# A change to a kernel

A Trainium2 kernel in raw Bass. Each change is traced through the code before it is run; then its result is given, and at the end why.

## The inputs

From the reference program:

~~~python
kernel_name = 'mk_gnn_resnorm_d4_gnn_r64_02f18a'
~~~

The reference program's inputs, by name, type and shape:

~~~text
x: float32 [100000, 64]
src: int32 [50000]
dst: int32 [50000]
edge_attr_32: float32 [50000, 32]
edge_attr_64: float32 [50000, 64]
edge_type_10: int32 [50000]
L0_gnn_W1: float32 [64, 128]
L0_gnn_b1: float32 [128]
L0_gnn_W2: float32 [128, 64]
L0_gnn_b2: float32 [64]
L1_gnn_W_out: float32 [64, 64]
L1_gnn_b_out: float32 [64]
L1_gnn_attn_w: float32 [128]
L1_gnn_res_W: float32 [64, 64]
L1_gnn_res_b: float32 [64]
L2_gnn_relation_weight: float32 [10, 64, 64]
L2_gnn_res_fc_w: float32 [64, 64]
L2_gnn_res_fc2_w: float32 [64, 64]
L3_gnn_mW1: float32 [160, 128]
L3_gnn_mb1: float32 [128]
L3_gnn_mW2: float32 [128, 64]
L3_gnn_mb2: float32 [64]
L3_gnn_uW1: float32 [128, 128]
L3_gnn_ub1: float32 [128]
L3_gnn_uW2: float32 [128, 64]
L3_gnn_ub2: float32 [64]
~~~

## The kernel

This version passes the check below. Parts that the changes do not touch are left out, as marked.

~~~python
from contextlib import ExitStack
import concourse.bass as bass
from concourse import mybir
F32 = mybir.dt.float32
BF16 = mybir.dt.bfloat16
I32 = mybir.dt.int32
F16 = mybir.dt.float16
ALU = mybir.AluOpType
ACT = mybir.ActivationFunctionType
AX_X = mybir.AxisListType.X
P = 128
NODES = 100000
# ... lines 13 to 20 left out
BLOCKS = 98
# ... lines 22 to 40 left out
AHEAD = 6
# ... lines 42 to 49 left out
    def done(self, n):
        return self.part(n, self.step)
# ... lines 52 to 58 left out
    def done(self, n):
        return self.of.part(n, self.k)
# ... lines 61 to 66 left out
    def done(self, n):
        return self.base[n % self.depth] + self.step * (n // self.depth + 1)
# ... lines 69 to 103 left out
def over_turns(*stages):
    for turn in range(max(lag + blocks for _, lag, blocks in stages)):
        for stage, lag, blocks in stages:
            if 0 <= turn - lag < blocks:
                stage(turn - lag)
# ... lines 109 to 111 left out
def build(nc, ctx, ins, out):
# ... lines 113 to 712 left out
    class Nodes:
        def __init__(self, c, layer, fed_by=None):
# ... lines 715 to 746 left out
            if layer != "attention":
                self.projected, self.bent = sig.get("n_projected"), sig.get("n_bent")
# ... lines 749 to 785 left out
        def turn(self, pe, n):
# ... lines 787 to 794 left out
            for q in range(ROWS // 2):
                if self.fed_by is None:
                    pair = self.rows[:, n % AHEAD, 2 * q:2 * q + 2, :].rearrange("p j d -> p (j d)")
                else:
                    pair = self.fed_by.res[:, n % 4, 2 * q:2 * q + 2, :].rearrange("p j d -> p (j d)")
                last = nc.tensor.transpose(self.turned_t[:, q * P:(q + 1) * P], pair, ident[:, :])
            last.then_inc(self.turned[n], 1)
        def project(self, pe, n):
            pe.wait_ge(self.copied[n], self.copied.done(n))
            if n >= 1:
                pe.wait_ge(self.bent[n - 1], self.bent.done(n - 1))
# ... lines 806 to 814 left out
        def convolve(self, pe, n):
            pe.wait_ge(self.bent[n], self.bent.done(n))
# ... lines 817 to 823 left out
        def sum_up(self, pe, n):
# ... lines 825 to 828 left out
            else:
                pe.wait_ge(self.bent[n], self.bent.done(n))
# ... lines 831 to 835 left out
            def pair(q):
                return slice(q * P, (q + 1) * P)
            if self.gcn:
                nc.tensor.matmul(to[:, :], ones3[:, :], b2_wide[:, :, :].rearrange("k j d -> k (j d)"), start=False, stop=False,
                                 skip_group_check=True)
                for q in range(ROWS // 2):
                    last = nc.tensor.matmul(to[:, pair(q)], rows_s[:, pair(q)], cen_pair[:, :, :].rearrange("k j d -> k (j d)"),
                                            start=False, stop=True, skip_group_check=True)
            else:
# ... lines 845 to 848 left out
                for q in range(ROWS // 2):
                    if self.layer == "attention":
                        last = nc.tensor.matmul(to[:, pair(q)], rows_s[:, pair(q)], res_pair[:, :, :].rearrange("k j d -> k (j d)"),
                                                start=False, stop=True, skip_group_check=True)
                        continue
                    if self.layer == "relations":
                        nc.tensor.matmul(to[:, pair(q)], rows_s[:, pair(q)], slope_pair[:, :, :].rearrange("k j d -> k (j d)"),
                                         start=(q == 0), stop=False, skip_group_check=True)
                        last = nc.tensor.matmul(to[:, pair(q)], hidden[:, pair(q)], bent_pair[:, :, :].rearrange("k j d -> k (j d)"),
                                                start=False, stop=True, skip_group_check=True)
                        continue
                    nc.tensor.matmul(to[:, pair(q)], rows_s[:, pair(q)], cen_pair[:, :, 0:D], start=False, stop=False,
                                     skip_group_check=True)
                    for odd in range(2):
                        last = nc.tensor.matmul(to[:, q * P + odd * D:q * P + odd * D + D], hidden[:, odd, pair(q)], u_w2_cen[:, :],
# ... lines 864 to 875 left out
        def bend(self, act, n):
# ... lines 877 to 883 left out
            if self.mlp:
                nc.scalar.activation(self.hidden[:, n % 2], self.hidden_t[:, :, :], ACT.Relu,
                                     bias=(b1_col if self.gcn else u_b1)[:, 0:1]).then_inc(self.bent[n], 1)
            else:
                nc.scalar.activation(self.hidden[:, n % 2, :], self.hidden_t[:, :], ACT.Relu).then_inc(self.bent[n], 1)
# ... lines 889 to 909 left out
        def powers(self, dve, n):
# ... lines 911 to 928 left out
    def own_phase():
        with ExitStack() as c:
# ... lines 931 to 939 left out
            with nc.Block() as block:
                @block.gpsimd
                def _(pool):
                    def gather(n):
# ... lines 944 to 954 left out
                    over_turns((gather, 0, BLOCKS))
                @block.sync
                def _(sp):
# ... lines 958 to 971 left out
                    over_turns((store_fed, AHEAD + FED_LAG + 2, BLOCKS), (store, AHEAD + 4, BLOCKS), (store_own, AHEAD + 1, BLOCKS), (load, 0, BLOCKS),
# ... lines 973 to 979 left out
                def _(pe):
# ... lines 981 to 992 left out
                    over_turns((sum_up, 3, BLOCKS), (convolve, 2, BLOCKS), (project, 1, BLOCKS), (turn, 0, BLOCKS),
                               (sum_fed, FED_LAG + 1, BLOCKS), (turn_fed, FED_LAG, BLOCKS))
                @block.scalar
                def _(act):
# ... lines 997 to 1013 left out
                    over_turns((squares, 3, BLOCKS), (roots, 3, BLOCKS), (bend, 1, BLOCKS), (copy, 0, BLOCKS), (widen, 0, BLOCKS),
                               (squares_fed, FED_LAG + 1, BLOCKS), (copy_fed, FED_LAG, BLOCKS), (roots_fed, FED_LAG + 1, BLOCKS))
                @block.vector
                def _(dve):
# ... lines 1018 to 1034 left out
                    def powers(n):
                        nodes.powers(dve, n)
# ... lines 1037 to 1040 left out
                    def powers_fed(n):
                        fed.powers(dve, n)
# ... lines 1043 to 1046 left out
                    over_turns((powers, 3, BLOCKS), (invert, 3, BLOCKS), (scale_rows, 3, BLOCKS), (copy_conv, 2, BLOCKS),
# ... lines 1048 to 1050 left out
    class SlotNorm:
# ... lines 1052 to 1075 left out
        def powers(self, dve, n):
# ... lines 1077 to 1130 left out
    def first_conv_phase():
        with ExitStack() as c:
# ... lines 1133 to 1150 left out
            projected, bent, convolved = sig.get("projected"), sig.get("bent"), sig.get("convolved")
            conv_made, terms_made = sig.get("conv_made"), sig.get("terms_made")
            zeros_set = sem("a_zeros_set")
            with nc.Block() as block:
                @block.gpsimd
                def _(pool):
                    def gather(n):
# ... lines 1158 to 1168 left out
                    over_turns((gather, 0, BLOCKS))
                @block.sync
                def _(sp):
# ... lines 1172 to 1196 left out
                    over_turns((store_nodes, 7, BLOCKS), (store, 7, BLOCKS), (load, 0, BLOCKS), (load_nodes, 0, BLOCKS), (load_rooted, 3, BLOCKS),
# ... lines 1198 to 1203 left out
                def _(pe):
# ... lines 1205 to 1212 left out
                    def project(n):
                        pe.wait_ge(root_in[n // GROUP], root_in.done(n // GROUP))
                        if n >= 1:
                            pe.wait_ge(bent[n - 1], bent.done(n - 1))
# ... lines 1217 to 1219 left out
                    def convolve(n):
                        pe.wait_ge(bent[n], bent.done(n))
# ... lines 1222 to 1232 left out
                    over_turns((sum_nodes, 2, BLOCKS), (convolve, 3, BLOCKS), (project_nodes, 1, BLOCKS), (turn, 1, BLOCKS),
                               (turn_nodes, 0, BLOCKS), (project, 2, BLOCKS))
                @block.scalar
                def _(act):
                    def bend(n):
# ... lines 1238 to 1240 left out
                        nc.scalar.activation(hidden[:, n % 2, :], hidden_t[:, :], ACT.Relu).then_inc(bent[n], 1)
# ... lines 1242 to 1249 left out
                    over_turns((bend, 3, BLOCKS), (squares_nodes, 2, BLOCKS), (roots_nodes, 2, BLOCKS), (bend_nodes, 1, BLOCKS),
                               (copy_nodes, 0, BLOCKS))
                @block.vector
                def _(dve):
# ... lines 1254 to 1285 left out
                    def powers_nodes(n):
                        nodes.powers(dve, n)
# ... lines 1288 to 1291 left out
                    over_turns((powers_nodes, 2, BLOCKS), (scale_conv, 3, BLOCKS), (add_terms, 3, BLOCKS), (invert_nodes, 2, BLOCKS),
                               (scale_nodes, 2, BLOCKS), (sum_up, 1, BLOCKS), (scale, 0, BLOCKS))
            sig.end_phase()
    def second_conv_phase():
        with ExitStack() as c:
# ... lines 1297 to 1309 left out
            with nc.Block() as block:
                @block.gpsimd
                def _(pool):
                    def gather(n):
# ... lines 1314 to 1323 left out
                    over_turns((gather, 0, BLOCKS))
                @block.sync
                def _(sp):
# ... lines 1327 to 1344 left out
                    over_turns((store_nodes, 7, BLOCKS), (store, 7, BLOCKS), (load, 0, BLOCKS), (load_nodes, 0, BLOCKS),
# ... lines 1346 to 1349 left out
                def _(pe):
# ... lines 1351 to 1377 left out
                    over_turns((sum_nodes, 2, BLOCKS), (add_up, 2, BLOCKS), (project_nodes, 1, BLOCKS), (turn, 1, BLOCKS),
                               (turn_nodes, 0, BLOCKS))
                @block.scalar
                def _(act):
# ... lines 1382 to 1393 left out
                    over_turns((squares_nodes, 2, BLOCKS), (squares, 2, BLOCKS), (roots_nodes, 2, BLOCKS), (roots, 2, BLOCKS),
                               (bend_nodes, 1, BLOCKS), (copy_nodes, 0, BLOCKS))
                @block.vector
                def _(dve):
# ... lines 1398 to 1407 left out
                    def powers(n):
                        norm.powers(dve, n)
# ... lines 1410 to 1417 left out
                    def powers_nodes(n):
                        nodes.powers(dve, n)
# ... lines 1420 to 1423 left out
                    over_turns((powers_nodes, 2, BLOCKS), (powers, 2, BLOCKS), (ease, 2, BLOCKS), (invert_nodes, 2, BLOCKS),
                               (scale_nodes, 2, BLOCKS), (invert, 2, BLOCKS), (mask, 2, BLOCKS), (scale, 2, BLOCKS), (sum_up, 1, BLOCKS))
            sig.end_phase()
    class Softmax:
        def __init__(self, c, chunk, back, many_shares):
# ... lines 1429 to 1453 left out
            self.scored = sig.get("f_scored", 1, n)
# ... lines 1455 to 1505 left out
        def keep(self, act, c, func, bias):
            act.wait_ge(self.scored[c], self.scored.done(c))
# ... lines 1508 to 1667 left out
    def attention_phase():
        X = CHUNK + 11
        RING, SCANS = X + 4, X + 4
        with ExitStack() as c:
# ... lines 1672 to 1685 left out
            with nc.Block() as block:
                @block.gpsimd
                def _(pool):
                    def gather(n):
# ... lines 1690 to 1700 left out
                    over_turns((gather, 0, BLOCKS))
                @block.sync
                def _(sp):
# ... lines 1704 to 1721 left out
                    over_turns((load, 0, BLOCKS), (load_soft, 0, BLOCKS), soft.after(11, soft.store_betas, sp), (load_betas, X, BLOCKS),
# ... lines 1723 to 1725 left out
                def _(pe):
# ... lines 1727 to 1737 left out
                    def match(n):
# ... lines 1739 to 1744 left out
                        if n % CHUNK == CHUNK - 1:
# ... lines 1746 to 1750 left out
                            last.then_inc(soft.scored[k], 1)
# ... lines 1752 to 1767 left out
                    over_turns((turn, 1, BLOCKS + X), (add_up, X + 2, BLOCKS), (match, 2, BLOCKS),
# ... lines 1769 to 1772 left out
                def _(act):
# ... lines 1774 to 1779 left out
                    over_turns((roots, X + 3, BLOCKS), (squares, X + 2, BLOCKS),
                               soft.after(3, keep_chunk, act), soft.after(7, soft.weigh, act))
                @block.vector
                def _(dve):
# ... lines 1784 to 1809 left out
                        nc.vector.tensor_tensor_scan(scan[k, n % SCANS, :], keep[k, n % 4, :], rows_t[n % 2][k, :], carry,
                                                     ALU.mult, ALU.add).then_inc(scanned[n], 1)
                    def powers(n):
                        norm.powers(dve, n)
                    def match_source(n):
                        dve.wait_ge(gathered[n], gathered.done(n))
                        if n >= 2:
                            dve.wait_ge(score_kept[n - 2], score_kept.done(n - 2))
                        nc.vector.tensor_tensor(matched[:, n % 2], got[:, n % RING],
                                                source_row[:, :].unsqueeze(1).to_broadcast([P, TILES, D]), ALU.mult).then_inc(source_matched[n], 1)
                    def keep_score(n):
                        dve.wait_ge(source_matched[n], source_matched.done(n))
                        if n // CHUNK - 2 >= 0:
                            dve.wait_ge(soft.scored[n // CHUNK - 2], soft.scored.done(n // CHUNK - 2))
                        nc.vector.tensor_reduce(source_score[:, (n // CHUNK) % 2, :, n % CHUNK], matched[:, n % 2], AX_X,
                                                ALU.add).then_inc(score_kept[n], 1)
                    def invert(n):
                        norm.invert(dve, n)
                    def mask(n):
                        norm.mask(dve, n, is_last[:, cols_of(n)])
                    def scale(n):
                        norm.scale_rows(dve, n)
                    over_turns((invert, X + 3, BLOCKS), (weigh, X, BLOCKS), (sum_up, 1, BLOCKS + X), (match_source, 1, BLOCKS), (mask, X + 3, BLOCKS),
                               (scale, X + 3, BLOCKS), (powers, X + 2, BLOCKS), (keep_score, 1, BLOCKS),
                               soft.after(4, soft.raise_rows, dve), soft.after(5, soft.run_peaks, dve),
                               soft.after(6, soft.enter_peaks, dve), soft.after(6, soft.raise_all, dve), soft.after(6, soft.soften, dve),
                               soft.after(8, soft.sum_rows, dve), soft.after(9, soft.copy_fades, dve),
                               soft.after(9, soft.run_totals, dve), soft.after(10, soft.enter_totals, dve),
                               soft.after(10, soft.sum_all, dve), soft.after(10, soft.share_out, dve))
            sig.end_phase()
    def relation_phase():
        CH = 7
        X = CH + 8
        RING, SCANS = X + 4, X + 6
        with ExitStack() as c:
            soft = Softmax(c, CH, True, False)
            norm = SlotNorm(c, sums=1)
            got = sb(c, "r_got", [P, RING, TILES, D])
            rows = sb(c, "r_rows", [P, 3, TILES, P])
            keep = sb(c, "r_keep", [P, 3, EDGE_BLOCK])
            scan = sb(c, "r_scan", [P, SCANS, EDGE_BLOCK])
            masked = sb(c, "r_masked", [P, 2, PAIRS, EDGE_BLOCK])
            half = sb(c, "r_half", [P, 3, EDGE_BLOCK], BF16)
            pick = sb(c, "r_pick", [P, 4, EDGE_BLOCK], BF16)
            feats = sb(c, "r_feats", [P, 3, TILES, 2, D])
            picked = sb(c, "r_picked", [P, 2, EDGE_BLOCK])
            bent = sb(c, "r_bent", [P, 2, EDGE_BLOCK])
            pair = sb(c, "r_pair", [P, 2, EDGE_BLOCK])
            flipped = sb(c, "r_flipped", [P, 2, EDGE_BLOCK])
            mixed = sb(c, "r_mixed", [P, 2, EDGE_BLOCK])
            plain = sb(c, "r_plain", [P, EDGE_BLOCK])
            leaky = sb(c, "r_leaky", [P, 2, EDGE_BLOCK])
            rows_t = pb(c, "r_rows_t", [P, EDGE_BLOCK])
            both_t = pb(c, "r_both_t", [P, EDGE_BLOCK])
            source_t = pb(c, "r_source_t", [P, EDGE_BLOCK])
            own_t = pb(c, "r_own_t", [P, EDGE_BLOCK])
            out_t = pb(c, "r_out_t", [P, EDGE_BLOCK])
            gathered = sig.landing("gathered", TILES)
            own_in, same_in, beta_in = sig.landing("own_in"), sig.landing("same_in"), sig.landing("beta_in")
            feats_in, half_in, pick_in = sig.landing("feats_in", 4), sig.landing("half_in", 1), sig.landing("pick_in", 2)
            weighed = sig.get("weighed")
            turned, scanned, copied = sig.get("turned", 1, BLOCKS + X), sig.get("scanned", 1, BLOCKS + X), sig.get("copied", 1, BLOCKS + X)
            joined, masks_made, projected = sig.get("joined"), sig.get("masks_made", PAIRS), sig.get("projected")
            picked_made, bent_made, paired, scored = sig.get("picked"), sig.get("bent"), sig.get("paired"), sig.get("scored")
            own_moved, moved_made, mixed_made, written = sig.get("sum_kept"), sig.get("moved"), sig.get("mixed", 2), sig.get("written")
            plain_made, leaked = sig.get("rising"), sig.get("leaked")
            cleared = sem("r_cleared")
            def block_of(n):
                return BLOCKS - 1 - n
            with nc.Block() as block:
                @block.gpsimd
                def _(pool):
                    def gather(n):
                        if n >= RING:
                            pool.wait_ge(weighed[n - RING], weighed.done(n - RING))
                        if n >= 4:
                            pool.wait_ge(gathered[n - 4], gathered.done(n - 4))
                        for t in range(TILES):
                            col = block_of(n) * TILES + t
                            nc.gpsimd.indirect_dma_start(
# ... lines 1890 to 1896 stand in the diff
                    sp.wait_ge(cleared, 3)
                    def load(n):
                        b = block_of(n)
                        if n >= 3:
                            sp.wait_ge(turned[n - 3], turned.done(n - 3))
                        sp.dma_start(rows[:, n % 3, :, D:P], of_slots(x2_table, b)).then_inc(own_in[n], 16)
                        if n >= 3:
                            sp.wait_ge(scanned[n - 3], scanned.done(n - 3))
                        sp.dma_start(keep[D:P, n % 3, :], flags_of(flags_f[1], b, D)).then_inc(same_in[n], 16)
                    def load_feats(n):
                        b = block_of(n)
                        attr, first = ins["edge_attr_64"], b * EDGE_BLOCK
                        if n >= 3:
                            sp.wait_ge(masks_made[n - 3], masks_made.done(n - 3))
                        sp.dma_start(half[:, n % 3, :], flags_of(half_b, b, P)).then_inc(half_in[n], 16)
                        if n >= 3:
                            sp.wait_ge(projected[n - 3], projected.done(n - 3))
                        for k in range(2):
                            if b == BLOCKS - 1:
                                whole = LEFT // P
                                sp.dma_start(feats[:, n % 3, 0:whole, k, :],
                                             attr[first:first + whole * P, :].rearrange("(t p) d -> p t d", p=P)).then_inc(feats_in[n], 16)
                                sp.dma_start(feats[0:LEFT - whole * P, n % 3, whole, k, :],
                                             attr[first + whole * P:EDGES, :]).then_inc(feats_in[n], 16)
                            else:
                                for h in range(2):
                                    sp.dma_start(feats[:, n % 3, 2 * h:2 * h + 2, k, :],
                                                 of_slots(attr, b)[:, 2 * h:2 * h + 2, :]).then_inc(feats_in[n], 16)
                        if n >= 4:
                            sp.wait_ge(picked_made[n - 4], picked_made.done(n - 4))
                        for k in range(2):
                            sp.dma_start(pick[k * D:k * D + D, n % 4, :], flags_of(pick_b[k], b, D)).then_inc(pick_in[n], 16)
                    def load_betas(m):
                        sp.wait_ge(soft.beta_out[m // CH], soft.beta_out.done(m // CH))
                        sp.wait_ge(scanned[m + X - 3], scanned.done(m + X - 3))
                        sp.dma_start(keep[0:D, (m + X) % 3, :], flags_of(betas[1], block_of(m), D)).then_inc(beta_in[m], 16)
                    def load_soft(n):
                        if n % CH == 0:
                            soft.load(sp, n // CH)
                    def store(n):
                        norm.store(sp, n, of_slots(x3_table, block_of(n)))
                    over_turns((load, 0, BLOCKS), (load_feats, 0, BLOCKS), (load_soft, 1, BLOCKS), soft.after(9, soft.store_betas, sp),
                               (load_betas, X, BLOCKS), (store, X + 5, BLOCKS))
                    norm.wait_stored(sp)
                @block.tensor
                def _(pe):
                    def turn(n):
                        if n < BLOCKS:
                            pe.wait_ge(own_in[n], own_in.done(n))
                        if n >= X:
                            if n >= X:
                                pe.wait_ge(weighed[n - X], weighed.done(n - X))
                        if n >= 1:
                            pe.wait_ge(scanned[n - 1], scanned.done(n - 1))
                        for t in range(TILES):
                            last = nc.tensor.transpose(rows_t[:, t * P:(t + 1) * P], rows[:, n % 3, t, :], ident[:, :])
                        last.then_inc(turned[n], 1)
                    def join(n):
                        pe.wait_ge(gathered[n], gathered.done(n))
                        pe.wait_ge(copied[n], copied.done(n))
                        for t in range(TILES):
                            last = nc.tensor.transpose(both_t[0:D, t * P:(t + 1) * P], got[:, n % RING, t, :], ident[:, :])
                        last.then_inc(joined[n], 1)
                    def project(n):
                        pe.wait_ge(feats_in[n], feats_in.done(n))
                        if n >= 1:
                            pe.wait_ge(bent_made[n - 1], bent_made.done(n - 1))
                        for t in range(TILES):
                            nc.tensor.matmul(own_t[:, t * P:(t + 1) * P], feats[:, n % 3, t].rearrange("p k d -> p (k d)"), ident[:, :],
                                             start=(t == 0), stop=False, skip_group_check=True)
                        if n >= 1:
                            pe.wait_ge(picked_made[n - 1], picked_made.done(n - 1))
                        for k in range(PAIRS):
                            pe.wait_ge(masks_made[n], masks_made.part(n, k + 1))
                            nc.tensor.matmul(source_t[:, :], rel_pair[0:D, k, :], masked[0:D, n % 2, k, :], start=(k == 0),
                                             stop=(k == PAIRS - 1), skip_group_check=True)
                            last = nc.tensor.matmul(own_t[:, :], rel_pair[D:P, k, :], masked[D:P, n % 2, k, :], start=False,
                                                    stop=(k == PAIRS - 1), skip_group_check=True)
                        last.then_inc(projected[n], 1)
                    def match(n):
                        pe.wait_ge(paired[n], paired.done(n))
# ... lines 1978 to 1980 left out
                        last = nc.tensor.matmul(soft.score_t[:, :], soft.slide(ones_cols, n), pair[:, n % 2, :],
                                                start=(n % CH == 0), stop=(n % CH == CH - 1), skip_group_check=True)
                        last.then_inc(scored[n], 1)
                        if n % CH == CH - 1:
                            pe.wait_ge(scored[n], scored.done(n))
                            pe.sem_inc(soft.scored[n // CH], 1)
# ... lines 1987 to 2005 left out
                    over_turns((turn, 1, BLOCKS + X), (write, X + 3, BLOCKS), (match, 4, BLOCKS), (join, 1, BLOCKS),
                               soft.after(6, soft.turn_ends, pe), soft.after(8, soft.turn_sums, pe), soft.after(9, turn_shares, pe),
                               (add_up, X + 4, BLOCKS), soft.after(6, soft.turn_peaks, pe), soft.after(8, soft.turn_totals, pe),
                               (project, 2, BLOCKS))
                @block.scalar
                def _(act):
                    def copy(n):
                        act.wait_ge(scanned[n], scanned.done(n))
                        if n >= SCANS:
                            act.wait_ge(norm.summed[n - SCANS], norm.summed.done(n - SCANS))
                        k = slice(0 if n >= X else D, P if n < BLOCKS else D)
                        nc.scalar.activation(scan[k, n % SCANS, :], both_t[k, :], ACT.Copy).then_inc(copied[n], 1)
                    def bend(n):
                        act.wait_ge(projected[n], projected.done(n))
                        if n >= 2:
                            act.wait_ge(paired[n - 2], paired.done(n - 2))
                        nc.scalar.activation(bent[:, n % 2, :], own_t[:, :], ACT.Tanh).then_inc(bent_made[n], 1)
                    def move_own(m):
                        if m >= 2:
                            act.wait_ge(mixed_made[m - 2], mixed_made.part(m - 2, 1))
                        nc.scalar.activation(flipped[0:D, m % 2, :], scan[D:P, m % SCANS, :], ACT.Copy).then_inc(own_moved[m], 1)
                    def move(m):
                        if m + X >= 0:
                            act.wait_ge(copied[m + X], copied.done(m + X))
                        if m >= 2:
                            act.wait_ge(mixed_made[m - 2], mixed_made.done(m - 2))
                        nc.scalar.activation(flipped[D:P, m % 2, :], scan[0:D, (m + X) % SCANS, :], ACT.Copy).then_inc(moved_made[m], 1)
                    def take(m):
                        act.wait_ge(written[m], written.done(m))
                        if m >= 1:
                            act.wait_ge(leaked[m - 1], leaked.done(m - 1))
                        nc.scalar.activation(plain[:, :], out_t[:, :], ACT.Copy).then_inc(plain_made[m], 1)
                    def squares(m):
                        norm.squares(act, m)
                    def roots(m):
                        norm.roots(act, m)
                    def keep_chunk(eng, k):
                        soft.keep(eng, k, ACT.Copy, None)
                    over_turns(soft.after(5, keep_chunk, act), (copy, 1, BLOCKS + X), (bend, 3, BLOCKS), (move, X + 1, BLOCKS), (move_own, X + 1, BLOCKS),
                               (take, X + 3, BLOCKS), (squares, X + 4, BLOCKS), (roots, X + 4, BLOCKS), soft.after(7, soft.weigh, act))
                @block.vector
                def _(dve):
                    nc.vector.memset(rows[:, :, :, :], 0.0).then_inc(cleared, 1)
                    nc.vector.memset(feats[:, :, :, :, :], 0.0).then_inc(cleared, 1)
                    nc.vector.memset(scan[0:D, X - 1, 0:1], 0.0).then_inc(cleared, 1)
                    dve.wait_ge(cleared, 3)
                    def weigh(m):
                        n = m + X
                        dve.wait_ge(soft.shares_kept[m // CH], soft.shares_kept.done(m // CH))
                        dve.wait_ge(gathered[m], gathered.done(m))
                        if n >= 3:
                            dve.wait_ge(turned[n - 3], turned.done(n - 3))
                        row = soft.row_of(m)
                        nc.vector.tensor_tensor(rows[:, n % 3, :, 0:D], got[:, m % RING, :, :],
                                                soft.own_share[:, (m // CH) % 2, :, row:row + 1].to_broadcast([P, TILES, D]),
                                                ALU.mult).then_inc(weighed[m], 1)
                    def sum_up(n):
                        dve.wait_ge(turned[n], turned.done(n))
                        lower, upper = n >= X, n < BLOCKS
                        if lower:
                            if n >= X:
                                dve.wait_ge(beta_in[n - X], beta_in.done(n - X))
                        if upper:
                            dve.wait_ge(same_in[n], same_in.done(n))
                        if min(n, BLOCKS) - 1 >= 0:
                            dve.wait_ge(masks_made[min(n, BLOCKS) - 1], masks_made.done(min(n, BLOCKS) - 1))
                        if n >= 1:
                            dve.wait_ge(copied[n - 1], copied.done(n - 1))
                        k = slice(0 if lower else D, P if upper else D)
                        carry = scan[k, (n - 1) % SCANS, 0:1] if n else 0.0
                        nc.vector.tensor_tensor_scan(both_t[k, ::-1], keep[k, n % 3, ::-1], rows_t[k, ::-1], carry,
                                                     ALU.mult, ALU.add).then_inc(scanned[n], 1)
                    def mask(n):
                        dve.wait_ge(joined[n], joined.done(n))
                        dve.wait_ge(half_in[n], half_in.done(n))
                        if n >= 2:
                            dve.wait_ge(projected[n - 2], projected.done(n - 2))
                        for k in range(PAIRS):
                            nc.vector.scalar_tensor_tensor(out=masked[:, n % 2, k, :], in0=half[:, n % 3, :], scalar=float(k),
                                                           in1=both_t[:, :], op0=ALU.is_equal, op1=ALU.mult).then_inc(masks_made[n], 1)
                    def pick_out(n):
                        dve.wait_ge(projected[n], projected.done(n))
                        dve.wait_ge(pick_in[n], pick_in.done(n))
# ... lines 2089 to 2100 stand in the diff
                            dve.wait_ge(copied[m + X], copied.done(m + X))
                        if m >= 2:
                            dve.wait_ge(written[m - 2], written.done(m - 2))
                        nc.vector.tensor_tensor(mixed[0:D, m % 2, :], flipped[0:D, m % 2, :], scan[0:D, (m + X) % SCANS, :], ALU.add).then_inc(mixed_made[m], 1)
                        dve.wait_ge(moved_made[m], moved_made.done(m))
                        nc.vector.tensor_tensor(mixed[D:P, m % 2, :], flipped[D:P, m % 2, :], scan[D:P, m % SCANS, :], ALU.mult).then_inc(mixed_made[m], 1)
                    def leak(m):
                        dve.wait_ge(plain_made[m], plain_made.done(m))
                        if m >= 2:
                            dve.wait_ge(norm.summed[m - 2], norm.summed.done(m - 2))
                        nc.vector.scalar_tensor_tensor(out=leaky[:, m % 2, :], in0=plain[:, :], scalar=SLOPE, in1=plain[:, :],
                                                       op0=ALU.mult, op1=ALU.max).then_inc(leaked[m], 1)
                    def powers(m):
                        norm.powers(dve, m)
                    def invert(m):
                        norm.invert(dve, m)
                    def select(m):
                        norm.mask(dve, m, is_first[:, cols_of(block_of(m))])
                    def scale(m):
                        norm.scale_rows(dve, m)
                    def keep_shares(eng, k):
                        soft.keep_shares(eng, k, weighed, (k - 1) * CH - 1)
# ... lines 2123 to 2129 stand in the diff
                               soft.after(8, soft.enter_totals, dve), soft.after(8, soft.sum_all, dve), soft.after(8, soft.share_out, dve))
            sig.end_phase()
    def message_phase():
        with ExitStack() as c:
            norm = SlotNorm(c, masked=False, stored=False)
            rows = sb(c, "m_rows", [P, 4, TILES, P])
            feats = sb(c, "m_feats", [P, 4, TILES, DE])
            feats_s = sb(c, "m_feats_s", [DE, 2, EDGE_BLOCK])
            keep = sb(c, "m_keep", [P, 2, GROUP * EDGE_BLOCK], BF16)
            same = sb(c, "m_same", [P, 2, GROUP * EDGE_BLOCK], BF16)
            count = sb(c, "m_count", [6, 2, GROUP * EDGE_BLOCK], BF16)
            both = sb(c, "m_both", [P, 4, EDGE_BLOCK])
            total = sb(c, "m_total", [P, 2, EDGE_BLOCK])
            hidden = sb(c, "m_hidden", [P, 2, EDGE_BLOCK])
            rows_t = [pb(c, f"m_rows_t{h}", [P, EDGE_BLOCK]) for h in range(2)]
            feats_t = pb(c, "m_feats_t", [DE, EDGE_BLOCK])
            hidden_t = [pb(c, f"m_hidden_t{h}", [P, EDGE_BLOCK]) for h in range(2)]
            new_t = pb(c, "m_new_t", [P, EDGE_BLOCK])
            gathered, scattered = sig.landing("gathered", TILES), sig.landing("scattered", TILES)
            own_in, feats_in = sig.landing("own_in"), sig.landing("feats_in", 2)
            flags_in, count_in = sig.landing("flags_in", 2, 2, GROUPS), sig.landing("root_in", 1, 2, GROUPS)
            turned, feats_turned, scanned = sig.get("turned"), sig.get("feats_turned"), sig.get("scanned")
            feats_copied, projected, bent, summed = sig.get("feats_copied"), sig.get("projected"), sig.get("bent"), sig.get("added")
            renewed, curved = sig.get("renewed"), sig.get("curved")
            zeros_set = sem("m_zeros_set")
            with nc.Block() as block:
                @block.gpsimd
                def _(pool):
                    def gather(n):
                        if n >= 4:
                            pool.wait_ge(turned[n - 4], turned.done(n - 4))
                        for t in range(TILES):
                            nc.gpsimd.indirect_dma_start(
                                out=rows[:, n % 4, t, 0:D], out_offset=None, in_=x3_table,
                                in_offset=bass.IndirectOffsetOnAxis(ap=slot_idx[:, 1, n * TILES + t:n * TILES + t + 1], axis=0)
                            ).then_inc(gathered[n], 16)
                    def scatter(n):
                        pool.wait_ge(norm.ready[n], norm.ready.done(n))
                        for t in range(TILES):
                            nc.gpsimd.indirect_dma_start(
                                out=out, out_offset=bass.IndirectOffsetOnAxis(ap=put_out[:, n * TILES + t:n * TILES + t + 1], axis=0),
                                in_=norm.res[:, n % 4, t, :], in_offset=None, bounds_check=NODES - 1,
                                oob_is_err=False).then_inc(scattered[n], 16)
                    over_turns((gather, 0, BLOCKS), (scatter, 5, BLOCKS))
                    for n in range(BLOCKS - 4, BLOCKS):
                        pool.wait_ge(scattered[n], scattered.done(n))
                @block.sync
                def _(sp):
                    sp.wait_ge(zeros_set, 1)
                    def load(n):
                        if n >= 4:
                            sp.wait_ge(turned[n - 4], turned.done(n - 4))
                        sp.dma_start(rows[:, n % 4, :, D:P], of_slots(x3_table, n)).then_inc(own_in[n], 16)
                        if n >= 4:
                            sp.wait_ge(feats_turned[n - 4], feats_turned.done(n - 4))
                        attr, first = ins["edge_attr_32"], n * EDGE_BLOCK
                        if n == BLOCKS - 1:
                            whole = LEFT // P
                            sp.dma_start(feats[:, n % 4, 0:whole, :],
                                         attr[first:first + whole * P, :].rearrange("(t p) d -> p t d", p=P)).then_inc(feats_in[n], 16)
                            sp.dma_start(feats[0:LEFT - whole * P, n % 4, whole, :], attr[first + whole * P:EDGES, :]).then_inc(feats_in[n], 16)
                        else:
                            for h in range(2):
                                sp.dma_start(feats[:, n % 4, 2 * h:2 * h + 2, :], of_slots(attr, n)[:, 2 * h:2 * h + 2, :]).then_inc(feats_in[n], 16)
                    def load_flags(g):
                        if g >= 2:
                            sp.wait_ge(summed[0], summed.done(g * GROUP - GROUP - 1))
                        sp.dma_start(keep[D:P, g % 2, :], flags_b[0][slots_of(g)].partition_broadcast(D)).then_inc(flags_in[g], 16)
                        sp.dma_start(same[:, g % 2, :], flags_b[0][slots_of(g)].partition_broadcast(P)).then_inc(flags_in[g], 16)
                        if g >= 2:
                            sp.wait_ge(renewed[0], renewed.done(g * GROUP - GROUP - 1))
                        sp.dma_start(count[:, g % 2, :], count6[:, slots_of(g)]).then_inc(count_in[g], 16)
                    over_turns((load, 0, BLOCKS), (by_groups(load_flags), 0, BLOCKS))
                @block.tensor
                def _(pe):
                    def turn_feats(n):
                        pe.wait_ge(feats_in[n], feats_in.done(n))
                        if n >= 1:
                            pe.wait_ge(feats_copied[n - 1], feats_copied.done(n - 1))
                        for t in range(TILES):
# ... lines 2210 to 2247 left out
                    over_turns((add_up, 4, BLOCKS), (renew, 3, BLOCKS), (turn_feats, 1, BLOCKS), (turn, 1, BLOCKS), (project, 2, BLOCKS))
                @block.scalar
                def _(act):
# ... lines 2251 to 2255 left out
                    def bend(n):
                        act.wait_ge(projected[n], projected.done(n))
                        nc.scalar.activation(hidden_t[n % 2][:, :], hidden_t[n % 2][:, :], ACT.Relu, bias=m_b1[:, 0:1]).then_inc(bent[n], 1)
# ... lines 2259 to 2267 left out
                    over_turns((roots, 5, BLOCKS), (squares, 4, BLOCKS), (curve, 3, BLOCKS), (copy_feats, 1, BLOCKS), (bend, 2, BLOCKS))
                @block.vector
                def _(dve):
# ... lines 2271 to 2282 left out
                    def sum_up(n):
                        dve.wait_ge(bent[n], bent.done(n))
# ... lines 2285 to 2291 left out
                    def powers(n):
                        norm.powers(dve, n)
# ... lines 2294 to 2297 left out
                    over_turns((invert, 5, BLOCKS), (spread_own, 1, BLOCKS), (scale, 5, BLOCKS), (powers, 4, BLOCKS), (sum_up, 2, BLOCKS))
# ... lines 2299 to 2326 left out
~~~

## The check

Each version is built for the chip and then run in the instruction-level simulator with its race detector on. The run must end, and the outputs must be finite and agree with the reference within bounds. A version can fail by a data race, a semaphore race, a deadlock, NaN or inf, wrong values, a read of memory that it has not written, or a refusal by the build. The simulator fills memory that was never written with NaN and refuses most reads of bytes that still belong to an earlier tile.

## Change 1, to the kernel above

~~~diff
--- before.py
+++ after.py
@@ -1890,7 +1890,13 @@
                                 out=got[:, n % RING, t, :], out_offset=None, in_=x2_table,
                                 in_offset=bass.IndirectOffsetOnAxis(ap=slot_idx[:, 0, col:col + 1], axis=0)
                             ).then_inc(gathered[n], 16)
-                    over_turns((gather, 0, BLOCKS))
+                    def pair_up(n):
+                        pool.wait_ge(bent_made[n], bent_made.done(n))
+                        pool.wait_ge(picked_made[n], picked_made.done(n))
+                        if n >= 2:
+                            pool.wait_ge(scored[n - 2], scored.done(n - 2))
+                        nc.gpsimd.tensor_tensor(pair[:, n % 2, :], picked[:, n % 2, :], bent[:, n % 2, :], ALU.mult).then_inc(paired[n], 1)
+                    over_turns((gather, 0, BLOCKS), (pair_up, 9, BLOCKS))
                 @block.sync
                 def _(sp):
                     soft.load_first(sp)
@@ -2089,12 +2095,6 @@
                         if n >= 2:
                             dve.wait_ge(paired[n - 2], paired.done(n - 2))
                         nc.vector.tensor_tensor(picked[:, n % 2, :], source_t[:, :], pick[:, n % 4, :], ALU.mult).then_inc(picked_made[n], 1)
-                    def pair_up(n):
-                        dve.wait_ge(bent_made[n], bent_made.done(n))
-                        dve.wait_ge(picked_made[n], picked_made.done(n))
-                        if n >= 2:
-                            dve.wait_ge(scored[n - 2], scored.done(n - 2))
-                        nc.vector.tensor_tensor(pair[:, n % 2, :], picked[:, n % 2, :], bent[:, n % 2, :], ALU.mult).then_inc(paired[n], 1)
                     def mix(m):
                         dve.wait_ge(own_moved[m], own_moved.done(m))
                         if m + X >= 0:
@@ -2123,7 +2123,7 @@
                     over_turns((sum_up, 1, BLOCKS + X), (pick_out, 3, BLOCKS), (mix, X + 2, BLOCKS),
                                soft.after(6, soft.run_peaks, dve), soft.after(8, soft.copy_fades, dve),
                                soft.after(8, soft.run_totals, dve), soft.after(9, keep_shares, dve), (weigh, X, BLOCKS), (mask, 1, BLOCKS),
-                               (powers, X + 4, BLOCKS), (pair_up, 3, BLOCKS), (leak, X + 3, BLOCKS),
+                               (powers, X + 4, BLOCKS), (leak, X + 3, BLOCKS),
                                soft.after(5, soft.raise_rows, dve), soft.after(6, soft.enter_peaks, dve), soft.after(6, soft.raise_all, dve),
                                soft.after(6, soft.soften, dve), soft.after(7, soft.sum_rows, dve),
                                (invert, X + 4, BLOCKS), (select, X + 4, BLOCKS), (scale, X + 4, BLOCKS),
~~~

### Trace

1. Hunk list.
 - Hunk 1 (gpsimd): `pair_up` is defined on the pool queue. It touches `pair`, `picked`, `bent`, `paired`, `bent_made`, `picked_made` and `scored`. The pool loop becomes `over_turns((gather, 0, BLOCKS), (pair_up, 9, BLOCKS))`.
 - Hunk 2 (vector): the same body is removed, with its three waits.
 - Hunk 3 (vector): `(pair_up, 3, BLOCKS)` leaves the DVE list.

2. Operand legality of `nc.gpsimd.tensor_tensor(pair[:, n % 2, :], picked[:, n % 2, :], bent[:, n % 2, :], ALU.mult)`. All three come from `sb(...)`, shape [128, 2, EDGE_BLOCK], so none is PSUM. The Trainium skill's GPSIMD reference bars PSUM and describes `TENSOR_TENSOR` on that engine. The operands are legal.

3. Are the bytes written before the read? `bent` slot n%2 comes from ACT `bend`, which increments `bent_made[n]`; `picked` comes from DVE `pick_out`, which increments `picked_made[n]`. Both are waited on in the new body. The preceding pool work is gathers into `got`, a separate buffer. First trip, n=0: slot 0, both waits present.

4. Is slot reuse covered? `pair` slot n%2 was last read by match(n-2), and `scored[n - 2]` is waited on. `picked` and `bent` are rewritten only after `paired[n-2]`, through the waits in `pick_out` and `bend`. The removed block took only waits that the new body repeats. The memory accesses of the pair are ordered across engines; the internals of `sig` are left out, so the semaphore mapping is not judged.

5. Can the pool queue reach each `pair_up` in time? `over_turns` issues the stages of a turn in list order, and `pool.wait_ge` blocks everything behind it on that queue. Constants: CH = 7, X = 15, RING = X+4 = 19.
 - Pool turns 0 to 8: gathers only, waiting at most on `gathered[n - 4]`.
 - Turn 9: gather(9), then pair_up(0).
 - Turn 18: gather(18), with 18 < 19 so no `weighed` wait, then pair_up(9).
 - Turn 19: gather(19) waits on `weighed[0]`, and pair_up(10) stands behind it.
 So `paired[10]` cannot be raised before `weighed[0]`.

6. What does `weighed[0]` need? DVE `weigh` has lag X, so weigh(0) is in DVE turn 15. The list there opens with `(sum_up, 1, ...)`, `(pick_out, 3, BLOCKS)`, and `weigh` comes later. In turn 15 pick_out(12) precedes weigh(0), and its line `dve.wait_ge(paired[n - 2], paired.done(n - 2))` asks for `paired[10]`. Hence:
 - pool: pair_up(10) is behind gather(19), which waits for weigh(0);
 - DVE: weigh(0) is behind pick_out(12), which waits for pair_up(10).
 That is a closed cycle.

7. Could either side escape through queue order? The DVE runs its waits in program order, as the pool does, and both stages stand in the printed lists. Every named n is below BLOCKS = 98, so neither guard skips them. Nothing else increments `weighed` or `paired` in the printed lines of this phase. The cycle holds on every schedule.

8. Does the DVE actually get to turn 15? PE turn 14 runs turn(13), then match(10), which waits on `paired[10]` and blocks. join(13), with lag 1, stands after match in that turn and is never issued. DVE turn 14 passes pick_out(11), which needs `paired[9]` from pool turn 18, then stops at mask(13) on `joined[13]`. This refines step 6: the DVE stops one turn earlier, and weigh(0) is still unreachable. The loop is gather(19) → weigh(0) → mask(13) → join(13) → match(10) → pair_up(10) → gather(19).

9. Is there a stop before that? Through pair_up(9) the pool needs `scored[7]`, from match(7) in PE turn 11, which needs `paired[7]` from pool turn 16; no `weighed` is involved up to turn 18. ACT bend(9) in turn 12 needs `paired[7]`, likewise met. The first nine or ten blocks flow.

10. Old placement for contrast: pair_up(10) sat in DVE turn 13, ahead of weigh(0) in turn 15, so no such loop existed. A lag of 9 on the pool places it behind gather(19), whose slot is freed only by turn 15.

11. Weighing. Legality and data ordering of the moved multiply close in steps 2 to 4. The wait cycle of steps 5 to 8 is independent of timing and comes at the first reuse of the `got` ring. The forecast is that the relation phase stops, with pool, PE and DVE each waiting on another.

Verdict before the run: it deadlocks (chance of passing: 3 in 100).

### Result

The version deadlocked.

~~~text
DeadlockException: Deadlock detected!
simulate(): machine quiescent with 13 timeline(s) still parked — deadlock:
  Core 0: PE waits for PL, PL waits for DVE, DVE waits for PE.
  Core 0: PE is stuck at I-48576 (Matmult, kernel.py:1987): paired (Sem233) is 10 and must be >= 11. PL I-44734 (TensorTensor, kernel.py:1898) would add 1, but comes 10 instructions after I-44718, where PL is stuck; 87 more instructions would add to it.
  Core 0: PL is stuck at I-44718 (EventSemaphore, just before kernel.py:1889): weighed (Sem215) is 98 and must be >= 99. DVE I-55824 (TensorTensor, kernel.py:2065) would add 1, but comes 24 instructions after I-55783, where DVE is stuck; 97 more instructions would add to it.
  Core 0: DVE is stuck at I-55783 (TensorCopy, kernel.py:1603): f_tensor (Sem204) is 37 and must be >= 38. PE I-48587 (Matmult, kernel.py:1599) would add 1, but comes 8 instructions after I-48576, where PE is stuck; 67 more instructions would add to it.
  Core 0: SP is stuck at I-46398 (DMACopy, kernel.py:1929): projected (Sem189
~~~

## Trying a fix

Step 5 found this: `pair_up(10)` (PL I-44734) is behind `gather(19)`, whose `weighed[0]` wait needs 99; PE lacks paired 11. DVE stops at f_tensor 38 instead of step 8's mask(13). The pool lag must be below 8; 5 keeps the multiply there. The SP line is cut.

~~~diff
--- before.py
+++ after.py
@@ -1897,5 +1897,5 @@
                             pool.wait_ge(scored[n - 2], scored.done(n - 2))
                         nc.gpsimd.tensor_tensor(pair[:, n % 2, :], picked[:, n % 2, :], bent[:, n % 2, :], ALU.mult).then_inc(paired[n], 1)
-                    over_turns((gather, 0, BLOCKS), (pair_up, 9, BLOCKS))
+                    over_turns((gather, 0, BLOCKS), (pair_up, 5, BLOCKS))
                 @block.sync
                 def _(sp):
~~~

With lag 5, gather(n+5) needs weighed[n-14], from DVE turn n+1, before match(n) in PE turn n+4. In the other direction, inputs of pair_up(n) need DVE and PE turn n+3, whose latest gather is n+2, already issued. No count or buffer changes. The remaining risk is a race hidden by the early stop, or a left-out wait in `match` or the softmax stages; the waits on paired, scored, picked_made and bent_made cover the printed accesses. Chance of passing: 88 in 100.

The patched version passed the check.

The run confirms that lag 5 ends the deadlock with no race or wrong value reported; the patched version was not run on a chip. The patch cures the fault and adds no wait. The multiply stays on the pool queue, and only four turns of the change's lag are given up. The bound "below 8" was not tested, and it rests on left-out lines of the Softmax stages, so it is only likely.

## Why change 1 failed

The deciding rule comes from the code: a wait holds back every later instruction on its queue, so each `pair_up` that the producer of `weighed` needs must be issued before the `gather` that waits for it. Before the change, the multiply stood in the DVE list at lag 3, clear of the gathers. A chip would hang too: the Trainium skill's page on debugging hangs lists unsatisfiable semaphore waits as a cause.

The trace in hindsight. The verdict was right, and step 5 decided it: `paired[10]` stands behind `gather(19)`, which waits for `weighed[0]`. PE stopping at match(10) in step 8 also matches the message.

Step 8 is false in one link: DVE "then stops at mask(13) on `joined[13]`". The message stops it at a TensorCopy waiting for `f_tensor` 38. That copy likely belongs to `soft.copy_fades`, listed before `mask`, so the reported edge from DVE to PE runs through `f_tensor`, not join(13). The bodies of the Softmax stages are left out, but their places in the stage lists are printed, and step 8 passed over them.

Step 4 left the `sig` internals open. The failing run stopped too early to settle them, but the patched version passed the race detector with the same waits and increments.

To carry over. When a stage moves to another engine's in-order queue, check each wait that stands ahead of it there: every trip of the moved stage that the wait's producer needs, through all engines, must be issued before that wait. The first reuse of a ring is often the first such wait.
